# A change to a kernel

A Trainium2 kernel in Tile for eight cores. Each change is traced through the code before it is run; then its result is given, and at the end why.

## The inputs

From the reference program:

~~~python
kernel_name = 'mk_macaron_d1_jaxref_r8_179046'
~~~

The reference program's inputs, by name, type and shape, before any split over the cores:

~~~text
L0_attn_x: bfloat16 [8, 512, 128]
L0_attn_W_qkv: bfloat16 [128, 384]
L0_attn_b_qkv: bfloat16 [384]
L0_attn_W_out: bfloat16 [128, 128]
L0_attn_b_out: bfloat16 [128]
L0_ffn_gate_w: bfloat16 [64, 128]
L0_ffn_gate_b: bfloat16 [64]
L0_ffn_w1: bfloat16 [64, 88, 128]
L0_ffn_w2: bfloat16 [64, 128, 88]
L0_ffn_w3: bfloat16 [64, 88, 128]
L0_ffn_ws1: bfloat16 [176, 128]
L0_ffn_ws2: bfloat16 [128, 176]
L0_ffn_ws3: bfloat16 [176, 128]
~~~

## The kernel

This version passes the check below.

~~~python
import numpy as np
import ml_dtypes
from concourse import mybir, bass, masks
AF = mybir.ActivationFunctionType
ALU = mybir.AluOpType
AX = mybir.AxisListType
BF = mybir.dt.bfloat16
F16 = mybir.dt.float16
F32 = mybir.dt.float32
I16 = mybir.dt.int16
U16 = mybir.dt.uint16
ALLC = ("core_a", "core_b", "hbm")
GROUPS = [list(range(8))]
def input_shard_spec():
    return {
        "L0_attn_x": (ALLC, None, None),
        "L0_ffn_w1": (ALLC, None, None),
        "L0_ffn_w2": (ALLC, None, None),
        "L0_ffn_w3": (ALLC, None, None),
    }
def _consts():
    p = np.arange(128)[:, None]
    m = np.arange(128)[None, :]
    c256 = np.arange(256)[None, :]
    bf = {}
    bf["ident"] = (p == m) * 1.0
    bf["lt"] = (p < m) * 1.0 - 1024.0 * (p == m)
    for b in range(2):
        q = p + 128 * b
        bf["pfx%d" % b] = ((q % 8) == (c256 % 8)) * (q // 8 < c256 // 8) * 1.0
    bf["cmask"] = (p <= m) * 1.0
    bf["negm"] = (p > m) * -1.0e30
    bf["blk"] = (p // 8 == np.arange(144)[None, :] // 9) * 1.0
    he = np.arange(32)[None, :]
    bf["diag"] = (p % 8 == he % 8) * 1.0
    bf["ones"] = np.ones((128, 128))
    h16 = {}
    h16["v"] = (c256 // 8) * 128 + p - 2048.0
    h16["sel1"] = (p // 8 == m % 16) * 1.0
    h16["ident16"] = (p == m) * 1.0
    f = {}
    f["rm"] = ((p // 8) % 4 == np.arange(4)[None, :]) * 1.0
    chh = np.arange(32)[None, :]
    f["m2"] = (((chh // 2) % 4 == (p % 64) // 16) & (chh % 2 == p // 64)) * 1.0
    f["rb"] = 1.0 - ((p % 64) - 32.0) ** 2
    y = np.arange(4096)[None, :]
    ca = ((p % 64) == y // 64) * np.where(p < 64, 2.0 * ((y % 64) - 32.0), -1.0)
    def pack(d, dt):
        off, o, arrs = {}, 0, []
        for k, a in d.items():
            w = a.shape[1]
            off[k] = (o, w)
            arrs.append(a)
            pad = (-w) % 4
            if pad:
                arrs.append(np.zeros((128, pad)))
            o += w + pad
        return np.ascontiguousarray(np.concatenate(arrs, 1)).astype(dt), off
    return pack(bf, ml_dtypes.bfloat16), pack(h16, np.float16), pack(f, np.float32), np.ascontiguousarray(ca).astype(np.float16)
def kernel(tc, ins, outs):
    nc = tc.nc
    (abf, obf), (a16, o16), (af, of), aca = _consts()
    s_q = 8.0 ** -0.5
    with (
        tc.tile_pool(name="cst", bufs=1) as cst,
        tc.tile_pool(name="wk", bufs=2) as wk,
        tc.tile_pool(name="sm", bufs=4) as sm,
        tc.tile_pool(name="ps", bufs=1, space=bass.MemoryType.PSUM) as psp,
    ):
        cnt = [0]
        def ps(tag, shape, dt=F32):
            n = {"c": 3, "b": 1, "o": 1}[tag]
            cnt[0] += 1
            return psp.tile(shape, dt, tag=tag, bufs=n, name="ps%d" % cnt[0])
        warm = cst.tile([128, 1], F32, name="warm")
        nc.vector.memset(warm[:], 0.0)
        nc.scalar.activation(warm[:], warm[:], AF.Tanh)
        mh = cst.tile([128, 4], F32, name="mh")
        nc.vector.memset(mh[:], -0.5)
        x0 = cst.tile([128, 4, 128], BF, name="x0")
        xv = ins["L0_attn_x"][:, :, :].rearrange("o (j p) d -> p (o j) d", p=128)
        nc.sync.dma_start(out=x0[:, 0:2, :], in_=xv[:, 0:2, :])
        nc.scalar.dma_start(out=x0[:, 2:4, :], in_=xv[:, 2:4, :])
        gw = cst.tile([64, 128], BF, name="gw")
        nc.scalar.dma_start(out=gw[:], in_=ins["L0_ffn_gate_w"][:, :])
        cb_t = cst.tile([128, abf.shape[1]], BF, name="cb_t")
        nc.sync.dma_start(out=cb_t[:], in_=nc.inline_tensor(abf, name="cst_bf16")[:, :])
        gbb = cst.tile([128, 64], BF, name="gbb")
        nc.scalar.dma_start(out=gbb[:], in_=ins["L0_ffn_gate_b"][:].unsqueeze(0).broadcast_to([128, 64]))
        cf_t = cst.tile([128, af.shape[1]], F32, name="cf_t")
        nc.sync.dma_start(out=cf_t[:], in_=nc.inline_tensor(af, name="cst_f32")[:, :])
        ch_t = cst.tile([128, a16.shape[1]], F16, name="ch_t")
        nc.sync.dma_start(out=ch_t[:], in_=nc.inline_tensor(a16, name="cst_f16")[:, :])
        def CB(k):
            o, w = obf[k]
            return cb_t[:, o:o + w]
        def CH(k):
            o, w = o16[k]
            return ch_t[:, o:o + w]
        def CF(k):
            o, w = of[k]
            return cf_t[:, o:o + w]
        ws1n = cst.tile([88, 2, 128], BF, name="ws1n")
        nc.sync.dma_start(out=ws1n[:], in_=ins["L0_ffn_ws1"][:, :].rearrange("(s i) d -> i s d", i=88))
        ws3n = cst.tile([88, 2, 128], BF, name="ws3n")
        nc.sync.dma_start(out=ws3n[:], in_=ins["L0_ffn_ws3"][:, :].rearrange("(s i) d -> i s d", i=88))
        ws2n = cst.tile([128, 176], BF, name="ws2n")
        nc.sync.dma_start(out=ws2n[:], in_=ins["L0_ffn_ws2"][:, :])
        w1n = cst.tile([88, 8, 128], BF, name="w1n")
        nc.sync.dma_start(out=w1n[:], in_=ins["L0_ffn_w1"][:, :, :].rearrange("e i d -> i e d"))
        w3n = cst.tile([88, 8, 128], BF, name="w3n")
        nc.sync.dma_start(out=w3n[:], in_=ins["L0_ffn_w3"][:, :, :].rearrange("e i d -> i e d"))
        w2n = cst.tile([128, 8, 88], BF, name="w2n")
        nc.sync.dma_start(out=w2n[:], in_=ins["L0_ffn_w2"][:, :, :].rearrange("e d i -> d e i"))
        ca_t = cst.tile([128, 4096], F16, name="ca_t")
        nc.sync.dma_start(out=ca_t[:], in_=nc.inline_tensor(aca, name="cst_ca")[:, :])
        wqkv = cst.tile([128, 384], BF, name="wqkv")
        nc.sync.dma_start(out=wqkv[:], in_=ins["L0_attn_W_qkv"][:, :])
        wo = cst.tile([128, 128], BF, name="wo")
        nc.sync.dma_start(out=wo[:], in_=ins["L0_attn_W_out"][:, :])
        bq = cst.tile([128, 2], BF, name="bq")
        nc.sync.dma_start(out=bq[:], in_=ins["L0_attn_b_qkv"][0:256].rearrange("(s p) -> p s", p=128), allow_slow_non_contiguous=True)
        brow = cst.tile([1, 256], BF, name="brow")
        nc.sync.dma_start(out=brow[:, 0:128], in_=ins["L0_attn_b_qkv"][256:384].unsqueeze(0))
        nc.sync.dma_start(out=brow[:, 128:256], in_=ins["L0_attn_b_out"][:].unsqueeze(0))
        idf = cst.tile([128, 128], F32, name="idf")
        masks.make_identity(nc, idf[:])
        identb = CB("ident")
        v1 = cst.tile([128, 4, 16, 9], BF, name="v1")
        nc.gpsimd.memset(v1[:], 1.0)
        xbig = cst.tile([128, 3 * 4096], BF, name="xbig")
        xall = xbig[:, 4096:8192]
        yall = cst.tile([128, 8, 4, 128], BF, name="yall")
        Amat = cst.tile([128, 32, 512], BF, name="Amat")
        gwT = cst.tile([128, 64], F32, name="gwT")
        bqs = cst.tile([128, 6], F32, name="bqs")
        epsf = 1e-4
        wts = {}
        def prep_shared():
            ws1T = cst.tile([128, 2, 88], BF, name="ws1T")
            ws3T = cst.tile([128, 2, 88], BF, name="ws3T")
            ws2T = cst.tile([88, 2, 128], BF, name="ws2T")
            t = ps("c", [128, 4, 88], BF)
            for s in range(2):
                nc.tensor.transpose(t[:, s, :], ws1n[:, s, :], identb[0:88, 0:88])
                nc.tensor.transpose(t[:, 2 + s, :], ws3n[:, s, :], identb[0:88, 0:88])
            nc.scalar.copy(ws1T[:], t[:, 0:2, :])
            nc.scalar.copy(ws3T[:], t[:, 2:4, :])
            t = ps("c", [88, 2, 128], BF)
            for s in range(2):
                nc.tensor.transpose(t[:, s, :], ws2n[:, s * 88:(s + 1) * 88], identb)
            nc.scalar.mul(ws2T[:], t[:], 0.25)
            wts["s"] = (ws1T, ws3T, ws2T)
        def prep_experts():
            w1T = cst.tile([128, 8, 88], BF, name="w1T")
            w3T = cst.tile([128, 8, 88], BF, name="w3T")
            w2T = cst.tile([88, 8, 128], BF, name="w2T")
            for src, dst in ((w1n, w1T), (w3n, w3T)):
                t = ps("c", [128, 8, 88], BF)
                for e in range(8):
                    nc.tensor.transpose(t[:, e, :], src[:, e, :], identb[0:88, 0:88])
                nc.scalar.copy(dst[:], t[:])
            t = ps("c", [88, 8, 128], BF)
            for e in range(8):
                nc.tensor.transpose(t[:, e, :], w2n[:, e, :], identb)
            nc.scalar.copy(w2T[:], t[:])
            wts["e"] = (w1T, w3T, w2T)
            nc.vector.tensor_scalar(bqs[:, 0:1], bq[:, 0:1], s_q, float(-np.log(s_q)), op0=ALU.mult, op1=ALU.add)
            nc.vector.tensor_scalar(bqs[:, 1:2], bq[:, 0:1], epsf / s_q, None, op0=ALU.add)
            nc.vector.tensor_copy(bqs[:, 2:3], bq[:, 1:2])
            nc.vector.tensor_scalar(bqs[:, 3:4], bq[:, 1:2], epsf, None, op0=ALU.add)
        def layernorm(xs, outs_):
            n = len(xs)
            mv = sm.tile([128, n, 2], F32, name="mv%d" % n)
            rs = sm.tile([128, n], F32, name="rs%d" % n)
            for i in range(n):
                st = sm.tile([128, 6], F32, name="st")
                nc.vector.bn_stats(st[:], xs[i])
                nc.vector.bn_aggr(mv[:, i, :], st[:])
            ve = sm.tile([128, n], F32, name="ve%d" % n)
            nc.vector.tensor_scalar(ve[:], mv[:, :, 1], 1e-5, None, op0=ALU.add)
            nc.gpsimd.tensor_tensor(rs[:], ve[:], mh[:, 0:n], op=ALU.pow)
            for i in range(n):
                nc.vector.tensor_scalar(outs_[i], xs[i], mv[:, i, 0:1], rs[:, i:i + 1], op0=ALU.subtract, op1=ALU.mult)
        def exchange(tag, out_ap, in_ap, pat, kind):
            with tc.collective(replica_groups=GROUPS, shared_outs=[out_ap], sems=1, stream=tag) as cc:
                (recv,) = cc.sems
                inc = cc.remote_dma_broadcast_einops(out_ap, in_ap, remote_sem=recv, **{kind: pat})
                cc.wait_inc(recv, inc, acquire=[out_ap])
        def ffn(xin, xTb, xT32, xout, emit, post):
            exchange("big", xall.rearrange("p (r f) -> p r f", r=8), xTb[:], "R p f -> S p R f", "repeat")
            if "s" not in wts:
                t = ps("b", [128, 64], BF)
                nc.tensor.transpose(t[:], gw[:], identb[0:64, 0:64])
                nc.vector.tensor_copy(gwT[:], t[:])
            lg = ps("b", [128, 4, 64])
            for j in range(4):
                nc.tensor.matmul(lg[:, j, :], lhsT=xT32[:, j * 128:(j + 1) * 128], rhs=gwT[:], start=True, stop=True)
            mx = sm.tile([128, 4], F32, name="mx")
            nc.vector.tensor_reduce(mx[:], lg[:], axis=AX.X, op=ALU.max)
            ex = wk.tile([128, 4, 64], F32, name="ex")
            nc.vector.tensor_tensor(ex[:], lg[:], mx[:].unsqueeze(2).broadcast_to([128, 4, 64]), op=ALU.subtract)
            nc.scalar.activation(ex[:], ex[:], AF.Exp)
            if "s" not in wts:
                prep_shared()
            ws1T, ws3T, ws2T = wts["s"]
            sums = sm.tile([128, 4], F32, name="sums")
            nc.vector.tensor_reduce(sums[:], ex[:], axis=AX.X, op=ALU.add)
            rsm = sm.tile([128, 4], F32, name="rsm")
            nc.vector.reciprocal(rsm[:], sums[:])
            sel = wk.tile([128, 4, 64], F32, name="sel")
            m8 = sm.tile([128, 4, 8], F32, name="m8")
            msend = wk.tile([128, 8, 4, 8], BF, name="msend")
            wsend = wk.tile([128, 8, 4, 8], BF, name="wsend")
            for j in range(4):
                nc.vector.scalar_tensor_tensor(sel[:, j, :], ex[:, j, :], rsm[:, j:j + 1], gbb[:], op0=ALU.mult, op1=ALU.add)
                nc.vector.max(m8[:, j, :], sel[:, j, :])
                nc.vector.tensor_scalar(msend[:, :, j, :], sel[:, j, :].rearrange("p (s e) -> p s e", s=8), m8[:, j, 5:6], None, op0=ALU.is_ge)
            mrx = wk.tile([128, 256], BF, name="mrx")
            exchange("m", mrx[:].rearrange("p (r f) -> p r f", r=8), msend[:].rearrange("p s j e -> p s (j e)"), "R p S f -> S p R f", "rearrange")
            rq = sm.tile([128, 4], F32, name="rq")
            nc.vector.tensor_scalar(rq[:], rsm[:], 0.25, None, op0=ALU.mult)
            for j in range(4):
                nc.vector.scalar_tensor_tensor(wsend[:, :, j, :], ex[:, j, :].rearrange("p (s e) -> p s e", s=8), rq[:, j:j + 1], msend[:, :, j, :], op0=ALU.mult, op1=ALU.mult)
            wrx = wk.tile([128, 256], BF, name="wrx")
            exchange("w", wrx[:].rearrange("p (r f) -> p r f", r=8), wsend[:].rearrange("p s j e -> p s (j e)"), "R p S f -> S p R f", "rearrange")
            hs = wk.tile([88, 2, 512], BF, name="hs")
            def shared(s):
                AB = ps("c", [88, 2, 512])
                nc.tensor.matmul(AB[:, 0, :], lhsT=ws1T[:, s, :], rhs=xTb[:], start=True, stop=True)
                nc.tensor.matmul(AB[:, 1, :], lhsT=ws3T[:, s, :], rhs=xTb[:], start=True, stop=True)
                th = wk.tile([88, 512], BF, name="ths")
                nc.scalar.activation(th[:], AB[:, 0, :], AF.Tanh, scale=0.5)
                nc.vector.scalar_tensor_tensor(th[:], th[:], 1.0, AB[:, 0, :], op0=ALU.add, op1=ALU.mult)
                nc.vector.tensor_tensor(hs[:, s, :], th[:], AB[:, 1, :], op=ALU.mult)
            shared(0)
            if "e" not in wts:
                prep_experts()
            w1T, w3T, w2T = wts["e"]
            pt = ps("b", [128, 260])
            pos, tt = pt[:, 0:256], pt[:, 256:258]
            for b in range(2):
                nc.tensor.matmul(tt[:, b:b + 1], lhsT=mrx[:, b * 128:(b + 1) * 128], rhs=CB("ones")[:, 0:1], start=True, stop=True)
            tot = sm.tile([128, 2], BF, name="tot")
            nc.vector.tensor_copy(tot[:], tt)
            nc.tensor.matmul(pos, lhsT=CB("lt"), rhs=mrx[:], start=True, stop=False)
            for b in range(2):
                nc.tensor.matmul(pos, lhsT=tot[:, b:b + 1].broadcast_to([128, 128]), rhs=CB("pfx%d" % b), start=False, stop=(b == 1))
            P = wk.tile([128, 256], I16, name="P")
            nc.vector.tensor_scalar(P[:], pos, 1024.0, None, op0=ALU.add)
            us = wk.tile([128, 256], BF, name="us")
            nc.gpsimd.tensor_scalar(us[:], P[:], -32, 32, op0=ALU.add, op1=ALU.min)
            urx = wk.tile([128, 256], BF, name="urx")
            exchange("v", urx[:].rearrange("p (r f) -> p r f", r=8), us[:].rearrange("p (s f) -> p s f", s=8), "R p S f -> S p R f", "rearrange")
            lo = wk.tile([128, 256], I16, name="lo")
            hi = wk.tile([128, 256], I16, name="hi")
            nc.vector.tensor_scalar(lo[:], P[:], 15, None, op0=ALU.bitwise_and)
            nc.vector.tensor_scalar(hi[:], P[:], 0x7FF0, None, op0=ALU.bitwise_and)
            LO = wk.tile([128, 32, 16, 8], BF, name="LO")
            HI = wk.tile([128, 4, 256], BF, name="HI")
            HV = wk.tile([128, 4, 256], F16, name="HV")
            HW = wk.tile([128, 4, 256], BF, name="HW")
            for l in range(16):
                nc.vector.tensor_scalar(LO[:, :, l, :], lo[:].rearrange("p (t e) -> p t e", e=8), float(l), None, op0=ALU.is_equal)
            for h in range(4):
                nc.vector.tensor_scalar(HI[:, h, :], hi[:], float(16 * h), None, op0=ALU.is_equal)
            tk = ps("b", [128, 32])
            for b in range(2):
                bs = slice(b * 128, b * 128 + 128)
                nc.vector.tensor_tensor(HV[:, :, bs], HI[:, :, bs], CH("v")[:, bs].unsqueeze(1).broadcast_to([128, 4, 128]), op=ALU.mult)
                for T in range(b * 16, b * 16 + 16):
                    nc.tensor.matmul(tk[:], lhsT=LO[:, T, :, :].rearrange("p l e -> p (l e)"), rhs=HV[:, :, T * 8:(T + 1) * 8], start=(T == 0), stop=(T == 31))
            dm = wk.tile([128, 4, 8], F16, name="dm")
            nc.vector.tensor_tensor(dm[:].rearrange("p h e -> p (h e)"), tk[:], CB("diag"), op=ALU.mult)
            ixp = ps("b", [128, 8, 4])
            nc.tensor.matmul(ixp[:], lhsT=CH("sel1"), rhs=dm[:].rearrange("p h e -> p e h"), start=True, stop=True)
            idx = wk.tile([128, 33], U16, name="idx")
            nc.vector.memset(idx[:, 32:33], 0)
            nc.vector.tensor_scalar(idx[:, 0:32], ixp[:].rearrange("p e h -> p (e h)"), 2048.0, None, op0=ALU.add)
            xg = wk.tile([128, 516], BF, name="xg")
            nc.gpsimd.indirect_copy(xg[:], xall, idx[:], i_know_this_is_slow=True)
            U = wk.tile([128, 4, 2, 64], F16, name="U")
            uv = urx[:].rearrange("p (s j e) -> p j s e", s=8, j=4)
            nc.scalar.copy(U[:, :, 0, :].rearrange("p j (s e) -> p j s e", s=8), uv)
            nc.scalar.activation(U[:, :, 1, :].rearrange("p j (s e) -> p j s e", s=8), uv, AF.Square)
            vt = ps("c", [128, 512], F16)
            for j in range(4):
                nc.tensor.transpose(vt[:, j * 128:(j + 1) * 128], U[:, j, :, :].rearrange("p a e -> p (a e)"), CH("ident16"))
            VR = wk.tile([128, 512], F16, name="VR")
            nc.scalar.copy(VR[:], vt[:])
            def build(k, on_act):
                t = ps("c", [128, 2, 512])
                for i in range(2):
                    q = 2 * k + i
                    nc.tensor.matmul(t[:, i, :], lhsT=ca_t[:, q * 128:(q + 1) * 128], rhs=VR[:], start=True, stop=True)
                if on_act:
                    nc.scalar.activation(Amat[:, 2 * k:2 * k + 2, :], t[:], AF.Relu, bias=CF("rb")[:, 0:1])
                else:
                    nc.vector.tensor_scalar(Amat[:, 2 * k:2 * k + 2, :], t[:], CF("rb")[:, 0:1], 0.0, op0=ALU.add, op1=ALU.max)
            nc.vector.tensor_tensor(HW[:], HI[:], wrx[:].unsqueeze(1).broadcast_to([128, 4, 256]), op=ALU.mult)
            wq = ps("b", [128, 32])
            for T in range(32):
                nc.tensor.matmul(wq[:], lhsT=LO[:, T, :, :].rearrange("p l e -> p (l e)"), rhs=HW[:, :, T * 8:(T + 1) * 8], start=(T == 0), stop=(T == 31))
            dw = wk.tile([128, 32], F16, name="dw")
            nc.vector.tensor_tensor(dw[:], wq[:], CB("diag"), op=ALU.mult)
            build(0, True)
            wsp = ps("b", [128, 32])
            nc.tensor.matmul(wsp[:], lhsT=CH("sel1"), rhs=dw[:], start=True, stop=True)
            wm = wk.tile([128, 4, 4, 2], F32, name="wm")
            nc.vector.tensor_tensor(wm[:], wsp[:].rearrange("p (h c g) -> p c h g", h=4, c=4), CF("m2").rearrange("p (c h g) -> p c h g", c=4, h=4), op=ALU.mult)
            W = sm.tile([128, 4], F32, name="W")
            nc.vector.tensor_reduce(W[:], wm[:].rearrange("p c h g -> p c (h g)"), axis=AX.X, op=ALU.add)
            for k in range(1, 6):
                build(k, k % 2 == 0)
            shared(1)
            AB = ps("c", [88, 2, 512])
            for e in range(8):
                sl = slice(e * 64, e * 64 + 64)
                nc.tensor.matmul(AB[:, 0, sl], lhsT=w1T[:, e, :], rhs=xg[:, sl], start=True, stop=True)
                nc.tensor.matmul(AB[:, 1, sl], lhsT=w3T[:, e, :], rhs=xg[:, sl], start=True, stop=True)
            th = wk.tile([88, 512], BF, name="th")
            hh = wk.tile([88, 512], BF, name="hh")
            Y = ps("b", [128, 4, 128])
            yb = wk.tile([128, 4, 128], BF, name="yb")
            for q in range(2):
                sl = slice(q * 256, q * 256 + 256)
                nc.scalar.activation(th[:, sl], AB[:, 0, sl], AF.Tanh, scale=0.5)
                nc.vector.scalar_tensor_tensor(th[:, sl], th[:, sl], 1.0, AB[:, 0, sl], op0=ALU.add, op1=ALU.mult)
                nc.vector.tensor_tensor(hh[:, sl], th[:, sl], AB[:, 1, sl], op=ALU.mult)
                for e in range(q * 4, q * 4 + 4):
                    r = 64 * (e % 2)
                    nc.tensor.matmul(Y[r:r + 64, e // 2, :], lhsT=hh[:, e * 64:e * 64 + 64], rhs=w2T[:, e, :], start=True, stop=True)
                for c in (2 * q, 2 * q + 1):
                    if c % 2:
                        nc.scalar.mul(yb[:, c, :], Y[:, c, :], W[:, c:c + 1])
                    else:
                        nc.vector.tensor_scalar(yb[:, c, :], Y[:, c, :], W[:, c:c + 1], None, op0=ALU.mult)
            exchange("big", yall[:].rearrange("p r c d -> p r (c d)"), yb[:].rearrange("p c d -> p (c d)"), "R p f -> S p R f", "repeat")
            for k in range(6, 16):
                build(k, k % 2 == 0)
            O = ps("o", [128, 4, 128])
            for j in range(4):
                js = slice(j * 128, j * 128 + 128)
                for s in range(2):
                    nc.tensor.matmul(O[:, j, :], lhsT=hs[:, s, js], rhs=ws2T[:, s, :], start=(s == 0), stop=False)
                for q in range(32):
                    nc.tensor.matmul(O[:, j, :], lhsT=Amat[:, q, js], rhs=yall[:, q // 4, q % 4, :], start=False, stop=(q == 31))
                nc.vector.tensor_tensor(xout[:, j, :], xin[:, j, :], O[:, j, :], op=ALU.add)
                emit(j)
                if j:
                    post(j - 1)
            post(3)
        x1 = cst.tile([128, 4, 128], F32, name="x1")
        xn = cst.tile([128, 4, 128], F32, name="xn")
        hn = cst.tile([128, 4, 128], BF, name="hn")
        hT = cst.tile([128, 512], BF, name="hT")
        qf = cst.tile([128, 512], BF, name="qf")
        kf = cst.tile([128, 512], BF, name="kf")
        qm = cst.tile([128, 4, 512], BF, name="qm")
        kt = cst.tile([128, 4, 128], BF, name="kt")
        def features(hf):
            sl = slice(hf * 256, hf * 256 + 256)
            z2 = ps("c", [128, 2, 512])
            for i, dst in ((0, qf), (1, kf)):
                z = z2[:, i, 0:256]
                nc.tensor.matmul(z, lhsT=wqkv[:, i * 128:(i + 1) * 128], rhs=hT[:, sl], start=True, stop=True)
            zv = ps("b", [128, 2, 128])
            for c in range(2):
                cs = slice((hf * 2 + c) * 128, (hf * 2 + c) * 128 + 128)
                nc.tensor.matmul(zv[:, c, :], lhsT=hT[:, cs], rhs=wqkv[:, 256:384], start=True, stop=False)
                nc.tensor.matmul(zv[:, c, :], lhsT=CB("ones")[0:1, :], rhs=brow[:, 0:128], start=False, stop=True)
            for i, dst in ((0, qf), (1, kf)):
                z = z2[:, i, 0:256]
                sc = s_q if i == 0 else 1.0
                e_ = wk.tile([128, 256], BF, name="e_")
                r_ = wk.tile([128, 256], BF, name="r_")
                nc.scalar.activation(e_[:], z, AF.Exp, scale=sc, bias=bqs[:, 2 * i:2 * i + 1])
                nc.vector.tensor_scalar(r_[:], z, bqs[:, 2 * i + 1:2 * i + 2], epsf / sc, op0=ALU.add, op1=ALU.max)
                nc.vector.scalar_tensor_tensor(dst[:, sl], e_[:], 1.0 / sc, r_[:], op0=ALU.min, op1=ALU.add)
            for r in range(4):
                nc.vector.tensor_scalar(qm[:, r, sl], qf[:, sl], CF("rm")[:, r:r + 1], None, op0=ALU.mult)
            nc.scalar.copy(v1[:, hf * 2:hf * 2 + 2, :, 0:8], zv[:].rearrange("p c (h f) -> p c h f", h=16))
            kp = ps("b", [128, 2, 128], BF)
            for c in range(2):
                cs = slice((hf * 2 + c) * 128, (hf * 2 + c) * 128 + 128)
                nc.tensor.transpose(kp[:, c, :], kf[:, cs], identb)
            nc.scalar.copy(kt[:, hf * 2:hf * 2 + 2, :], kp[:])
        tpa = {}
        def post1(j):
            if j % 2 == 0:
                tpa[0] = ps("c", [128, 256], BF)
            nc.tensor.transpose(tpa[0][:, (j % 2) * 128:(j % 2) * 128 + 128], hn[:, j, :], identb)
            if j % 2:
                nc.scalar.copy(hT[:, (j - 1) * 128:(j + 1) * 128], tpa[0][:])
                features(j // 2)
        xT32 = cst.tile([128, 512], F32, name="xT32")
        xTb = cst.tile([128, 512], BF, name="xTb")
        tp = ps("c", [128, 512])
        for g in range(2):
            layernorm([x0[:, j, :] for j in (2 * g, 2 * g + 1)], [xn[:, j, :] for j in (2 * g, 2 * g + 1)])
            for j in (2 * g, 2 * g + 1):
                nc.tensor.transpose(tp[:, j * 128:(j + 1) * 128], xn[:, j, :], idf[:])
            sl = slice(g * 256, g * 256 + 256)
            nc.scalar.copy(xTb[:, sl], tp[:, sl])
            nc.vector.tensor_copy(xT32[:, sl], tp[:, sl])
        ffn(x0, xTb, xT32, x1, lambda j: layernorm([x1[:, j, :]], [hn[:, j, :]]), post1)
        x2 = cst.tile([128, 4, 128], F32, name="x2")
        stp = ps("b", [128, 3, 144])
        for c in range(3):
            for cp in range(c + 1):
                nc.tensor.matmul(stp[:, c, :], lhsT=kt[:, cp, :], rhs=v1[:, cp, :, :], start=(cp == 0), stop=(cp == c))
        stt = wk.tile([128, 3, 144], BF, name="stt")
        nc.vector.tensor_tensor(stt[:], stp[:], CB("blk").unsqueeze(1).broadcast_to([128, 3, 144]), op=ALU.mult)
        oT = wk.tile([128, 4, 128], BF, name="oT")
        x2T32 = cst.tile([128, 512], F32, name="x2T32")
        x2Tb = cst.tile([128, 512], BF, name="x2Tb")
        def scores(c):
            cs = slice(c * 128, c * 128 + 128)
            Ss = [ps("c", [128, 2, 4, 128]) for _ in range(2)]
            for g in range(4):
                gp = slice(g * 32, g * 32 + 32)
                nc.tensor.matmul(Ss[g // 2][:, g % 2], lhsT=kf[gp, cs], rhs=qm[gp, :, cs], start=True, stop=(g < 2))
            for g in range(2):
                nc.tensor.matmul(Ss[1][:, g], lhsT=identb, rhs=CB("negm").unsqueeze(1).broadcast_to([128, 4, 128]), start=False, stop=True)
            sb = wk.tile([128, 16, 128], BF, name="sS")
            nc.vector.tensor_tensor(sb[:, 0:8, :], Ss[0][:].rearrange("p g h q -> p (g h) q"), CB("cmask").unsqueeze(1).broadcast_to([128, 8, 128]), op=ALU.mult)
            nc.scalar.activation(sb[:, 8:16, :], Ss[1][:].rearrange("p g h q -> p (g h) q"), AF.Relu)
            return sb
        def finish(c, sb):
            cs = slice(c * 128, c * 128 + 128)
            O = ps("o" if c % 2 else "b", [128, 400])
            Oh = O[:, 0:144].rearrange("p (h f) -> p h f", h=16)
            for h in range(16):
                nc.tensor.matmul(Oh[:, h, :], lhsT=sb[:, h, :], rhs=v1[:, c, h, :], start=(h == 0), stop=(c == 0 and h == 15))
            if c:
                nc.tensor.matmul(O[:, 0:144], lhsT=qf[:, cs], rhs=stt[:, c - 1, :], start=False, stop=True)
            dn = sm.tile([128, 16], F32, name="dn")
            nc.vector.tensor_scalar(dn[:], Oh[:, :, 8], 1e-6 / s_q, None, op0=ALU.add)
            nc.vector.reciprocal(dn[:], dn[:])
            on = wk.tile([128, 16, 8], BF, name="on")
            nc.vector.tensor_tensor(on[:], Oh[:, :, 0:8], dn[:].unsqueeze(2).broadcast_to([128, 16, 8]), op=ALU.mult)
            return O, on
        def project(c, O, on):
            tpo = ps("c", [128, 128], BF)
            nc.tensor.transpose(tpo[:], on[:].rearrange("p h f -> p (h f)"), identb)
            nc.scalar.copy(oT[:, c, :], tpo[:])
            pr = O[:, 256:384]
            nc.tensor.matmul(pr, lhsT=oT[:, c, :], rhs=wo[:], start=True, stop=False)
            nc.tensor.matmul(pr, lhsT=CB("ones")[0:1, :], rhs=brow[:, 128:256], start=False, stop=True)
            nc.vector.tensor_tensor(x2[:, c, :], x1[:, c, :], pr, op=ALU.add)
            layernorm([x2[:, c, :]], [xn[:, c, :]])
        def trans(c):
            t = ps("c", [128, 128])
            nc.tensor.transpose(t[:], xn[:, c, :], idf[:])
            sl = slice(c * 128, c * 128 + 128)
            nc.scalar.copy(x2Tb[:, sl], t[:])
            nc.vector.tensor_copy(x2T32[:, sl], t[:])
        sbs = scores(0)
        for c in range(4):
            O, on = finish(c, sbs)
            if c < 3:
                sbs = scores(c + 1)
            project(c, O, on)
            if c:
                trans(c - 1)
        trans(3)
        x3 = cst.tile([128, 4, 128], BF, name="x3")
        fall = cst.tile([128, 4, 8, 128], BF, name="fall")
        ov = outs[0][:, :, :].rearrange("r (j p) d -> j p r d", p=128)
        def emit(j):
            exchange("o%d" % j, fall[:, j, :, :], x3[:, j, :], "R p f -> S p R f", "repeat")
            nc.sync.dma_start(out=ov[j], in_=fall[:, j, :, :])
        ffn(x2, x2Tb, x2T32, x3, emit, lambda j: None)
~~~

## The check

Each version is built for the chip and then run in the instruction-level simulator with its race detector on. The run must end, and the outputs must be finite and agree with the reference within bounds. A version can fail by a data race, a semaphore race, a deadlock, NaN or inf, wrong values, a read of memory that it has not written, or a refusal by the build. The simulator fills memory that was never written with NaN and refuses most reads of bytes that still belong to an earlier tile. Tile gives a tile its slot at its first write; tiles of one tag take their slots in the order in which the code first writes them, while other ready work may be reordered; a deadlock over slots is found when the kernel is built.

## Change 1, to the kernel above

~~~diff
--- before.py
+++ after.py
@@ -66,6 +66,7 @@
         tc.tile_pool(name="wk", bufs=2) as wk,
         tc.tile_pool(name="sm", bufs=4) as sm,
         tc.tile_pool(name="ps", bufs=1, space=bass.MemoryType.PSUM) as psp,
+        tc.manual_schedule(engines={mybir.EngineType.PE, mybir.EngineType.Activation, mybir.EngineType.DVE, mybir.EngineType.SP}),
     ):
         cnt = [0]
         def ps(tag, shape, dt=F32):
@@ -112,8 +113,6 @@
         nc.sync.dma_start(out=w3n[:], in_=ins["L0_ffn_w3"][:, :, :].rearrange("e i d -> i e d"))
         w2n = cst.tile([128, 8, 88], BF, name="w2n")
         nc.sync.dma_start(out=w2n[:], in_=ins["L0_ffn_w2"][:, :, :].rearrange("e d i -> d e i"))
-        ca_t = cst.tile([128, 4096], F16, name="ca_t")
-        nc.sync.dma_start(out=ca_t[:], in_=nc.inline_tensor(aca, name="cst_ca")[:, :])
         wqkv = cst.tile([128, 384], BF, name="wqkv")
         nc.sync.dma_start(out=wqkv[:], in_=ins["L0_attn_W_qkv"][:, :])
         wo = cst.tile([128, 128], BF, name="wo")
@@ -123,6 +122,7 @@
         brow = cst.tile([1, 256], BF, name="brow")
         nc.sync.dma_start(out=brow[:, 0:128], in_=ins["L0_attn_b_qkv"][256:384].unsqueeze(0))
         nc.sync.dma_start(out=brow[:, 128:256], in_=ins["L0_attn_b_out"][:].unsqueeze(0))
+        ca_t = cst.tile([128, 4096], F16, name="ca_t")
         idf = cst.tile([128, 128], F32, name="idf")
         masks.make_identity(nc, idf[:])
         identb = CB("ident")
@@ -130,12 +130,17 @@
         nc.gpsimd.memset(v1[:], 1.0)
         xbig = cst.tile([128, 3 * 4096], BF, name="xbig")
         xall = xbig[:, 4096:8192]
-        yall = cst.tile([128, 8, 4, 128], BF, name="yall")
+        yall = cst.tile([128, 2, 8, 256], BF, name="yall")
         Amat = cst.tile([128, 32, 512], BF, name="Amat")
         gwT = cst.tile([128, 64], F32, name="gwT")
         bqs = cst.tile([128, 6], F32, name="bqs")
         epsf = 1e-4
         wts = {}
+        zrow = cst.tile([1, 512], BF, name="zrow")
+        nc.vector.memset(zrow[:], 0.0)
+        nl = cst.tile([128, 16], F32, name="nl")
+        for l in range(14, 16):
+            nc.vector.memset(nl[:, l:l + 1], -float(l))
         def prep_shared():
             ws1T = cst.tile([128, 2, 88], BF, name="ws1T")
             ws3T = cst.tile([128, 2, 88], BF, name="ws3T")
@@ -188,11 +193,10 @@
                 inc = cc.remote_dma_broadcast_einops(out_ap, in_ap, remote_sem=recv, **{kind: pat})
                 cc.wait_inc(recv, inc, acquire=[out_ap])
         def ffn(xin, xTb, xT32, xout, emit, post):
-            exchange("big", xall.rearrange("p (r f) -> p r f", r=8), xTb[:], "R p f -> S p R f", "repeat")
-            if "s" not in wts:
-                t = ps("b", [128, 64], BF)
-                nc.tensor.transpose(t[:], gw[:], identb[0:64, 0:64])
-                nc.vector.tensor_copy(gwT[:], t[:])
+            first = "s" not in wts
+            exchange("x", xall.rearrange("p (r f) -> p r f", r=8), xTb[:], "R p f -> S p R f", "repeat")
+            if first:
+                nc.sync.dma_start(out=ca_t[:], in_=nc.inline_tensor(aca, name="cst_ca")[:, :])
             lg = ps("b", [128, 4, 64])
             for j in range(4):
                 nc.tensor.matmul(lg[:, j, :], lhsT=xT32[:, j * 128:(j + 1) * 128], rhs=gwT[:], start=True, stop=True)
@@ -201,27 +205,26 @@
             ex = wk.tile([128, 4, 64], F32, name="ex")
             nc.vector.tensor_tensor(ex[:], lg[:], mx[:].unsqueeze(2).broadcast_to([128, 4, 64]), op=ALU.subtract)
             nc.scalar.activation(ex[:], ex[:], AF.Exp)
-            if "s" not in wts:
+            if first:
                 prep_shared()
             ws1T, ws3T, ws2T = wts["s"]
             sums = sm.tile([128, 4], F32, name="sums")
             nc.vector.tensor_reduce(sums[:], ex[:], axis=AX.X, op=ALU.add)
             rsm = sm.tile([128, 4], F32, name="rsm")
             nc.vector.reciprocal(rsm[:], sums[:])
+            sc = wk.tile([128, 4, 64], F32, name="sc")
+            nc.vector.tensor_tensor(sc[:], ex[:], rsm[:].unsqueeze(2).broadcast_to([128, 4, 64]), op=ALU.mult)
             sel = wk.tile([128, 4, 64], F32, name="sel")
+            nc.vector.tensor_tensor(sel[:], sc[:], gbb[:].unsqueeze(1).broadcast_to([128, 4, 64]), op=ALU.add)
             m8 = sm.tile([128, 4, 8], F32, name="m8")
+            for j in range(4):
+                nc.vector.max(m8[:, j, :], sel[:, j, :])
             msend = wk.tile([128, 8, 4, 8], BF, name="msend")
             wsend = wk.tile([128, 8, 4, 8], BF, name="wsend")
-            for j in range(4):
-                nc.vector.scalar_tensor_tensor(sel[:, j, :], ex[:, j, :], rsm[:, j:j + 1], gbb[:], op0=ALU.mult, op1=ALU.add)
-                nc.vector.max(m8[:, j, :], sel[:, j, :])
-                nc.vector.tensor_scalar(msend[:, :, j, :], sel[:, j, :].rearrange("p (s e) -> p s e", s=8), m8[:, j, 5:6], None, op0=ALU.is_ge)
+            nc.vector.tensor_tensor(msend[:].rearrange("p s j e -> p j s e"), sel[:].rearrange("p j (s e) -> p j s e", s=8), m8[:, :, 5:6].unsqueeze(3).broadcast_to([128, 4, 8, 8]), op=ALU.is_ge)
             mrx = wk.tile([128, 256], BF, name="mrx")
             exchange("m", mrx[:].rearrange("p (r f) -> p r f", r=8), msend[:].rearrange("p s j e -> p s (j e)"), "R p S f -> S p R f", "rearrange")
-            rq = sm.tile([128, 4], F32, name="rq")
-            nc.vector.tensor_scalar(rq[:], rsm[:], 0.25, None, op0=ALU.mult)
-            for j in range(4):
-                nc.vector.scalar_tensor_tensor(wsend[:, :, j, :], ex[:, j, :].rearrange("p (s e) -> p s e", s=8), rq[:, j:j + 1], msend[:, :, j, :], op0=ALU.mult, op1=ALU.mult)
+            nc.vector.scalar_tensor_tensor(wsend[:].rearrange("p s j e -> p j s e"), sc[:].rearrange("p j (s e) -> p j s e", s=8), 0.25, msend[:].rearrange("p s j e -> p j s e"), op0=ALU.mult, op1=ALU.mult)
             wrx = wk.tile([128, 256], BF, name="wrx")
             exchange("w", wrx[:].rearrange("p (r f) -> p r f", r=8), wsend[:].rearrange("p s j e -> p s (j e)"), "R p S f -> S p R f", "rearrange")
             hs = wk.tile([88, 2, 512], BF, name="hs")
@@ -233,16 +236,16 @@
                 nc.scalar.activation(th[:], AB[:, 0, :], AF.Tanh, scale=0.5)
                 nc.vector.scalar_tensor_tensor(th[:], th[:], 1.0, AB[:, 0, :], op0=ALU.add, op1=ALU.mult)
                 nc.vector.tensor_tensor(hs[:, s, :], th[:], AB[:, 1, :], op=ALU.mult)
-            shared(0)
-            if "e" not in wts:
+            if first:
                 prep_experts()
             w1T, w3T, w2T = wts["e"]
+            shared(0)
             pt = ps("b", [128, 260])
             pos, tt = pt[:, 0:256], pt[:, 256:258]
             for b in range(2):
                 nc.tensor.matmul(tt[:, b:b + 1], lhsT=mrx[:, b * 128:(b + 1) * 128], rhs=CB("ones")[:, 0:1], start=True, stop=True)
             tot = sm.tile([128, 2], BF, name="tot")
-            nc.vector.tensor_copy(tot[:], tt)
+            nc.scalar.copy(tot[:], tt)
             nc.tensor.matmul(pos, lhsT=CB("lt"), rhs=mrx[:], start=True, stop=False)
             for b in range(2):
                 nc.tensor.matmul(pos, lhsT=tot[:, b:b + 1].broadcast_to([128, 128]), rhs=CB("pfx%d" % b), start=False, stop=(b == 1))
@@ -260,10 +263,24 @@
             HI = wk.tile([128, 4, 256], BF, name="HI")
             HV = wk.tile([128, 4, 256], F16, name="HV")
             HW = wk.tile([128, 4, 256], BF, name="HW")
-            for l in range(16):
-                nc.vector.tensor_scalar(LO[:, :, l, :], lo[:].rearrange("p (t e) -> p t e", e=8), float(l), None, op0=ALU.is_equal)
+            lov = lo[:].rearrange("p (t e) -> p t e", e=8)
+            for l in range(14, 16):
+                sq = wk.tile([128, 256], BF, name="sq")
+                nc.scalar.activation(sq[:], lo[:], AF.Square, bias=nl[:, l:l + 1])
+                nc.scalar.activation(LO[:, :, l, :], sq[:].rearrange("p (t e) -> p t e", e=8), AF.Relu, scale=-1.0, bias=1.0)
+            for l in range(14):
+                nc.vector.tensor_scalar(LO[:, :, l, :], lov, float(l), None, op0=ALU.is_equal)
             for h in range(4):
                 nc.vector.tensor_scalar(HI[:, h, :], hi[:], float(16 * h), None, op0=ALU.is_equal)
+            U = wk.tile([128, 4, 2, 64], F16, name="U")
+            uv = urx[:].rearrange("p (s j e) -> p j s e", s=8, j=4)
+            nc.scalar.copy(U[:, :, 0, :].rearrange("p j (s e) -> p j s e", s=8), uv)
+            nc.scalar.activation(U[:, :, 1, :].rearrange("p j (s e) -> p j s e", s=8), uv, AF.Square)
+            vt = ps("c", [128, 512], F16)
+            for j in range(4):
+                nc.tensor.transpose(vt[:, j * 128:(j + 1) * 128], U[:, j, :, :].rearrange("p a e -> p (a e)"), CH("ident16"))
+            VR = wk.tile([128, 512], F16, name="VR")
+            nc.scalar.copy(VR[:], vt[:])
             tk = ps("b", [128, 32])
             for b in range(2):
                 bs = slice(b * 128, b * 128 + 128)
@@ -279,16 +296,8 @@
             nc.vector.tensor_scalar(idx[:, 0:32], ixp[:].rearrange("p e h -> p (e h)"), 2048.0, None, op0=ALU.add)
             xg = wk.tile([128, 516], BF, name="xg")
             nc.gpsimd.indirect_copy(xg[:], xall, idx[:], i_know_this_is_slow=True)
-            U = wk.tile([128, 4, 2, 64], F16, name="U")
-            uv = urx[:].rearrange("p (s j e) -> p j s e", s=8, j=4)
-            nc.scalar.copy(U[:, :, 0, :].rearrange("p j (s e) -> p j s e", s=8), uv)
-            nc.scalar.activation(U[:, :, 1, :].rearrange("p j (s e) -> p j s e", s=8), uv, AF.Square)
-            vt = ps("c", [128, 512], F16)
-            for j in range(4):
-                nc.tensor.transpose(vt[:, j * 128:(j + 1) * 128], U[:, j, :, :].rearrange("p a e -> p (a e)"), CH("ident16"))
-            VR = wk.tile([128, 512], F16, name="VR")
-            nc.scalar.copy(VR[:], vt[:])
-            def build(k, on_act):
+            def build(n, on_act):
+                k = 2 * n if n < 8 else 2 * (n - 8) + 1
                 t = ps("c", [128, 2, 512])
                 for i in range(2):
                     q = 2 * k + i
@@ -297,22 +306,27 @@
                     nc.scalar.activation(Amat[:, 2 * k:2 * k + 2, :], t[:], AF.Relu, bias=CF("rb")[:, 0:1])
                 else:
                     nc.vector.tensor_scalar(Amat[:, 2 * k:2 * k + 2, :], t[:], CF("rb")[:, 0:1], 0.0, op0=ALU.add, op1=ALU.max)
+            build(0, True)
             nc.vector.tensor_tensor(HW[:], HI[:], wrx[:].unsqueeze(1).broadcast_to([128, 4, 256]), op=ALU.mult)
             wq = ps("b", [128, 32])
             for T in range(32):
                 nc.tensor.matmul(wq[:], lhsT=LO[:, T, :, :].rearrange("p l e -> p (l e)"), rhs=HW[:, :, T * 8:(T + 1) * 8], start=(T == 0), stop=(T == 31))
+            build(1, True)
             dw = wk.tile([128, 32], F16, name="dw")
             nc.vector.tensor_tensor(dw[:], wq[:], CB("diag"), op=ALU.mult)
-            build(0, True)
             wsp = ps("b", [128, 32])
             nc.tensor.matmul(wsp[:], lhsT=CH("sel1"), rhs=dw[:], start=True, stop=True)
+            build(2, True)
             wm = wk.tile([128, 4, 4, 2], F32, name="wm")
             nc.vector.tensor_tensor(wm[:], wsp[:].rearrange("p (h c g) -> p c h g", h=4, c=4), CF("m2").rearrange("p (c h g) -> p c h g", c=4, h=4), op=ALU.mult)
             W = sm.tile([128, 4], F32, name="W")
             nc.vector.tensor_reduce(W[:], wm[:].rearrange("p c h g -> p c (h g)"), axis=AX.X, op=ALU.add)
-            for k in range(1, 6):
-                build(k, k % 2 == 0)
+            build(3, False)
+            build(4, True)
             shared(1)
+            build(5, True)
+            build(6, False)
+            build(7, True)
             AB = ps("c", [88, 2, 512])
             for e in range(8):
                 sl = slice(e * 64, e * 64 + 64)
@@ -325,26 +339,32 @@
             for q in range(2):
                 sl = slice(q * 256, q * 256 + 256)
                 nc.scalar.activation(th[:, sl], AB[:, 0, sl], AF.Tanh, scale=0.5)
+            for q in range(2):
+                sl = slice(q * 256, q * 256 + 256)
                 nc.vector.scalar_tensor_tensor(th[:, sl], th[:, sl], 1.0, AB[:, 0, sl], op0=ALU.add, op1=ALU.mult)
                 nc.vector.tensor_tensor(hh[:, sl], th[:, sl], AB[:, 1, sl], op=ALU.mult)
                 for e in range(q * 4, q * 4 + 4):
                     r = 64 * (e % 2)
                     nc.tensor.matmul(Y[r:r + 64, e // 2, :], lhsT=hh[:, e * 64:e * 64 + 64], rhs=w2T[:, e, :], start=True, stop=True)
                 for c in (2 * q, 2 * q + 1):
-                    if c % 2:
-                        nc.scalar.mul(yb[:, c, :], Y[:, c, :], W[:, c:c + 1])
-                    else:
-                        nc.vector.tensor_scalar(yb[:, c, :], Y[:, c, :], W[:, c:c + 1], None, op0=ALU.mult)
-            exchange("big", yall[:].rearrange("p r c d -> p r (c d)"), yb[:].rearrange("p c d -> p (c d)"), "R p f -> S p R f", "repeat")
-            for k in range(6, 16):
-                build(k, k % 2 == 0)
+                    nc.scalar.mul(yb[:, c, :], Y[:, c, :], W[:, c:c + 1])
+                exchange("y%d" % q, yall[:, q], yb[:, 2 * q:2 * q + 2, :].rearrange("p c d -> p (c d)"), "R p f -> S p R f", "repeat")
+            for n in range(8, 12):
+                build(n, n % 2 == 0)
             O = ps("o", [128, 4, 128])
-            for j in range(4):
-                js = slice(j * 128, j * 128 + 128)
+            nc.tensor.matmul(O[:], lhsT=zrow[:, 0:128], rhs=zrow[:], start=True, stop=False)
+            for j in range(4):
                 for s in range(2):
-                    nc.tensor.matmul(O[:, j, :], lhsT=hs[:, s, js], rhs=ws2T[:, s, :], start=(s == 0), stop=False)
-                for q in range(32):
-                    nc.tensor.matmul(O[:, j, :], lhsT=Amat[:, q, js], rhs=yall[:, q // 4, q % 4, :], start=False, stop=(q == 31))
+                    nc.tensor.matmul(O[:, j, :], lhsT=hs[:, s, j * 128:(j + 1) * 128], rhs=ws2T[:, s, :], start=False, stop=False)
+            def comb(j, hf, rr):
+                for r in rr:
+                    for i in range(2):
+                        nc.tensor.matmul(O[:, j, :], lhsT=Amat[:, 4 * r + 2 * hf + i, j * 128:(j + 1) * 128], rhs=yall[:, hf, r, i * 128:(i + 1) * 128], start=False, stop=(hf == 1 and r == 7 and i == 1))
+            for j in range(4):
+                comb(j, 0, range(8))
+                build(12 + j, j % 2 == 0)
+            for j in range(4):
+                comb(j, 1, range(8))
                 nc.vector.tensor_tensor(xout[:, j, :], xin[:, j, :], O[:, j, :], op=ALU.add)
                 emit(j)
                 if j:
@@ -395,6 +415,9 @@
                 features(j // 2)
         xT32 = cst.tile([128, 512], F32, name="xT32")
         xTb = cst.tile([128, 512], BF, name="xTb")
+        tg = ps("b", [128, 64], BF)
+        nc.tensor.transpose(tg[:], gw[:], identb[0:64, 0:64])
+        nc.scalar.copy(gwT[:], tg[:])
         tp = ps("c", [128, 512])
         for g in range(2):
             layernorm([x0[:, j, :] for j in (2 * g, 2 * g + 1)], [xn[:, j, :] for j in (2 * g, 2 * g + 1)])
~~~

### Trace

1. Hunks in order.
- Pools: `tc.manual_schedule(...)` over PE, Activation, DVE, SP; Pool is not listed.
- `ca_t`: the tile stays in `cst`, and its DMA moves into the first `ffn`.
- `yall` becomes [128, 2, 8, 256]. New `zrow` [1,512] BF and `nl` [128,16] F32, columns 14 and 15 written.
- `ffn` head: stream "big" becomes "x"; the `gwT` transpose leaves; `ca_t` load guarded by `first`.
- Gating: new `sc`; `sel`, `msend`, `wsend` each become one instruction; `rq` goes.
- `prep_experts` before `shared(0)`; `tot` copied on ScalarE.
- LO: l=14,15 on ScalarE through `sq`; U/vt/VR move earlier.
- `build(n)` renumbers k; builds are interleaved; all `yb` scalings go to ScalarE.
- "big" for y becomes "y0" and "y1"; O opens with a zero matmul; `comb` replaces the q loop.
- `tg` (tag "b") and `gwT` move before the first layernorm.

2. Manual order. Question: can code order on four engines close a cycle over PSUM slots? Tag "b" has one slot. Its order is tg, then per ffn lg, pt, tk, ixp, wq, wsp, Y. Each last read precedes the next first write in the text: `nc.scalar.copy(gwT[:], tg[:])` before lg; `tot` and `P` before tk; `dm` before ixp; `idx` before wq; `dw` before `matmul(wsp...)`; `wm` before Y; the four `yb` scalings before features' zv, and zv is copied before kp. Then stp, and finish(0), finish(2): O of c=0 is last read in `project(0)`, and the next "b" write is in finish(2). No cycle.

3. Tag "c", three slots of two banks (4 KiB), so 6+1+1 = 8 banks. A build tile is read by one relu right after its two matmuls. vt is copied to VR before `build(0, True)`. The expert AB is written after build(7) and last read in the q=1 pass, before build(8). In scores two tiles are live, then project takes one and trans one: at most two live at once. `tpa[0]` is first written in `post(0)`, inside j=1, and read in post(1), before features takes z2. Tag "o": ffn's O is finished at `post(3)` before finish(1) takes it, and finish(3) ends before the second ffn. Closed.

4. SP order. `ca_t` is issued after the x exchange in text, on SP with no operand wait of its own. The first reader is `lhsT=ca_t[:, q*128:...]` in build(0), after. In the second ffn `first` is false because `wts["s"]` exists, and `ca_t` keeps its bytes. `ov[j]` DMAs wait for `fall[:, j]`, acquired by `cc.wait_inc`. No later SP instruction is needed by an earlier one.

5. `gwT`: written by `nc.scalar.copy(gwT[:], tg[:])` from gw and identb, both loaded earlier, before `ffn(x0...)`. lg reads it in both calls. `first` is computed before `prep_shared` and `prep_experts`; both set `wts` before the lookups, and `shared(0)` reads only ws1T and ws3T.

6. Gating. sel = (ex*rsm)+gbb, the same fp32 order as before. `m8[:, :, 5:6]` [128,4,1], unsqueeze(3) gives [128,4,1,1], broadcast to [128,4,8,8]: the sixth largest per j, the same threshold. msend's view p j s e has steps 8, 32, 1. tensor_tensor already takes three free dims in `wm`, whose wsp view steps 2, 8, 1 cannot merge. wsend = sc*0.25*msend; multiplying by 0.25 is exact.

7. Is the 4-D scalar_tensor_tensor encodable? Output and in1 have free steps 8, 32, 1, which do not merge; in0 `sc` merges to one run of 256. The Trainium skill's page on DVE scalar operands names `s3s3d3_tt` as three 3-D patterns without immediates, and this instruction carries 0.25. Nothing there states the layout or dim limit of scalar_tensor_tensor. Its uses in the printed code have at most two free dims. This is a real open risk of a build refusal that no printed line settles either way.

8. ScalarE one-hots. lo is int16 in 0..15. `nl[:, l:l+1]` holds -14 or -15, memset before use. sq = (lo-l)^2: at most 196 for l=14 and 225 for l=15, integers under 256, so exact in BF. Relu(1-sq) is 1 at 0 and 0 otherwise. The DVE covers l=0..13; the two sets tile 0..15, so LO is fully written. `bias=1.0` is an immediate, which the ScalarE page allows. sq rotates through two slots. `tot` from PSUM on ScalarE is a legal read.

9. build numbering. n=0 gives k=0, Amat rows 0,1. n=3: k=6, rows 12,13. n=7: k=14, rows 28,29. n=8: k=1, rows 2,3. n=15: k=15, rows 30,31. Calls: 0..7 before the expert AB, 8..11 before O, 12..15 in the first j loop. `comb(j, 0, ...)` reads rows 4r and 4r+1, built by n=0..7. `comb(j, 1, ...)` reads 4r+2 and 4r+3, built by n=8..15, all issued before the second loop. No unwritten row.

10. y. yb columns 2q, 2q+1 go to `yall[:, q]` [128,8,256]; c=2*hf+i sits at `i*128`. The old pairing was Amat row q with yall[q//4, q%4]; the new 4r+2hf+i pairs with rank r, column 2hf+i. It is the same sum. y0 sends columns 0,1, which depend on Y[:, 0:2], written by e=0..3.

11. Accumulation bits. `matmul(O[:], zrow[:,0:128], zrow, start=True)` writes 512 fp32 columns on 128 partitions, one whole bank. Per the Trainium skill's PSUM page this clears the bits, then sets them on all it writes. Later start=False matmuls therefore add onto 0: 2 shared, 16 for half 0, 16 for half 1, per j. The stop flag falls at hf=1, r=7, i=1 for each j. No second start lies in that bank, so interleaving j loses nothing. DVE reads O[:, j] after its last matmul; the next comb writes the same bank, and Tile serializes same-bank accesses of two engines.

12. Cross-core reuse. Could ffn 2's x exchange overwrite a peer's xall while its indirect_copy still reads? A core reaches ffn 2 only after receiving y1 from every peer, and each peer's y1 derives from its own xg. For yall, second-call y needs all m masks, and a peer sends those after its first combine. Each stream carries one kind of transfer in the same order on every core.

13. cst sums to about 127,248 bytes, wk 2 x 39,392 = 78,784, sm about 2,304, padding about 100: roughly 208,400 against about 208 KiB. Spare is near 4.5 KB, with sc (2,048), sq (1,024), zrow and nl included. It fits.

14. Weighing. Values, slots, coverage of Amat and LO, and the zero-opened bank all close. The remaining doubt is step 7, a possible refusal of three free dims on scalar_tensor_tensor, not shown to be a rule. The riskiest new access is accumulation into O with interleaved j, closed by `matmul(O[:], lhsT=zrow[:, 0:128], rhs=zrow[:], start=True, stop=False)`. The forecast is a pass, with refusal as the main alternative.

Verdict before the run: it passes the check (chance of passing: 72 in 100).

### Result

The version was refused by the build.

~~~text
AssertionError: scalar_tensor_tensor: in1 lowers to [[256, 128], [8, 4], [32, 8], [1, 8]], which has 3 free dimensions of more than one element; the compiler back end takes at most two besides the partition dimension (contiguous dimensions merge: slice or rearrange the operand so that they do, or issue one scalar_tensor_tensor per outer index) (the compiler back end: "ScalarTensorTensor instruction requires 2D or 3D inputs")
~~~

## Trying a fix

Step 7 found it as a risk: in1, the `msend` view with steps 8, 32, 1 in the `wsend` instruction, keeps three free dimensions, and scalar_tensor_tensor takes two. Output shares them. One instruction per `j` leaves steps 32, 1; `msend`'s own three-dimensional write is a tensor_tensor, like `wm`.

~~~diff
--- before.py
+++ after.py
@@ -225,5 +225,6 @@
             mrx = wk.tile([128, 256], BF, name="mrx")
             exchange("m", mrx[:].rearrange("p (r f) -> p r f", r=8), msend[:].rearrange("p s j e -> p s (j e)"), "R p S f -> S p R f", "rearrange")
-            nc.vector.scalar_tensor_tensor(wsend[:].rearrange("p s j e -> p j s e"), sc[:].rearrange("p j (s e) -> p j s e", s=8), 0.25, msend[:].rearrange("p s j e -> p j s e"), op0=ALU.mult, op1=ALU.mult)
+            for j in range(4):
+                nc.vector.scalar_tensor_tensor(wsend[:, :, j, :], sc[:, j, :].rearrange("p (s e) -> p s e", s=8), 0.25, msend[:, :, j, :], op0=ALU.mult, op1=ALU.mult)
             wrx = wk.tile([128, 256], BF, name="wrx")
             exchange("w", wrx[:].rearrange("p (r f) -> p r f", r=8), wsend[:].rearrange("p s j e -> p s (j e)"), "R p S f -> S p R f", "rearrange")
~~~

Each operand now has free steps no worse than 32 and 1, the form that the passing version used, and the four instructions cover all of `wsend` with the same values. No tile is added, and DVE gains three instructions. The refusal may have hidden a later fault: the manual order on four engines, the ScalarE one-hots and the split y exchange have not yet run. That leaves a moderate risk beside a sure cure of the message. Chance of passing: 77 in 100.

The patched version stopped with an error in the simulator.

~~~text
concourse.bass_interp.WorkerFailure: Worker process crashed during simulation: 3 (exit code 1), 4 (exit code 1), 5 (exit code 1), 7 (exit code 1), 8 (exit code 1)
Worker 3 raised RuntimeError: I-686: start=False matmul into ps31_570 outside an open accumulation group in that PSUM bank (none started, already stopped, or the data belongs to another group): missing start=True?
(The other workers' errors are in this exception's `raised`, and on stderr.)
~~~

### A second try, on top of the first

The run shows the first fault gone and another that it hid. Counting the `ps` calls from `tg` makes the first ffn's `O` number 31. The zero matmul opens one group over its bank, and `comb(0, 1, range(8))` ends with stop=True. `comb(1, 1, range(8))` then adds with start=False in the closed bank; the likely failing matmul is its first. The `stop=(hf == 1 and r == 7 and i == 1)` flag set it off; a new start=True would clear the bits over the other partial sums. This repair keeps the group open until j=3 ends. No printed line shows that the simulator accepts a read inside an open group, so the adds move behind that stop; stopping at j=3 alone would leave three such reads.

~~~diff
--- before.py
+++ after.py
@@ -361,5 +361,5 @@
                 for r in rr:
                     for i in range(2):
-                        nc.tensor.matmul(O[:, j, :], lhsT=Amat[:, 4 * r + 2 * hf + i, j * 128:(j + 1) * 128], rhs=yall[:, hf, r, i * 128:(i + 1) * 128], start=False, stop=(hf == 1 and r == 7 and i == 1))
+                        nc.tensor.matmul(O[:, j, :], lhsT=Amat[:, 4 * r + 2 * hf + i, j * 128:(j + 1) * 128], rhs=yall[:, hf, r, i * 128:(i + 1) * 128], start=False, stop=(j == 3 and hf == 1 and r == 7 and i == 1))
             for j in range(4):
                 comb(j, 0, range(8))
@@ -367,4 +367,5 @@
             for j in range(4):
                 comb(j, 1, range(8))
+            for j in range(4):
                 nc.vector.tensor_tensor(xout[:, j, :], xin[:, j, :], O[:, j, :], op=ALU.add)
                 emit(j)
~~~

One start and one stop now enclose every matmul into the bank, and all four adds follow the stop, so no read meets an open group. The half split and the interleaved builds stay. Slot order is unchanged, since `post` still runs in the same order after the last build. What remains is what lies past this point: the attention, the second ffn and the cross-core reuse of buffers. Chance of passing: 84 in 100.

The patched version passed the check.

The run confirms one matmul group closed at j=3 with all four adds after it, and the per-`j` `wsend` calls; it was not run on a chip. For the check the patch cures both faults. It gives up overlap: the add, `emit` and `post` of j=0 now wait for the later `comb` calls. Whether the check accepts a read in an open group was not tested, so the deferral may be more order than needed.

## Why change 1 failed

The rule comes from the build: `scalar_tensor_tensor` takes at most two free dimensions of more than one element, counted after merging. Before the change one call per j kept to it.

The second rule comes from the simulator: in this kernel a start=False matmul needs an open accumulation group in its PSUM bank, and here the stop=True on the first slice, `O[:, 0, :]`, closed the group for the other slices of the bank. The message does not print the slice; the place is inferred from the code, and the passing patch agrees with it. Before the change each j opened and closed its own group in turn, with no other j's partial sum pending.

On a chip. The build refuses this version, so no program exists and nothing reaches a chip.

The trace in hindsight. Step 7 reached the first place and left the limit open; step 14 forecast a pass. Step 7 did note that the printed uses of `scalar_tensor_tensor` have at most two free dims. It did not weigh that the passing kernel looped over j for exactly this operation, while the three-dim forms printed there belong to `tensor_tensor` and, for `uv`, to ScalarE's copy and activation.

Step 6 took the legality of `msend` from `wm`, also a `tensor_tensor`; the build of the patched version bears that out.

Step 11 counted the starts and stopped there. It wrote "The stop flag falls at hf=1, r=7, i=1 for each j" and did not ask what the first of those four stops does to the adds that j=1 still has to make in the bank. Its account of the bits agrees with the Trainium skill's PSUM page, which also gives `last_mm` no observable effect on hardware and lets a synchronised read fall inside a group; the simulator's group rule is stricter. So moving the stop flag only satisfies the check, and a chip needs neither it nor the deferred adds. Step 14 repeated the gap: it called the zero-opened bank closed and step 7 the remaining doubt, and the simulator then refused that accumulation. Step 13's conclusion that the tiles fit is borne out; its byte total was not printed by any run.

To carry over. When per-index `scalar_tensor_tensor` calls are fused into one over a permuted view, write each operand's steps and counts after merging; more than two free dimensions of more than one element are refused, though `tensor_tensor` accepted such views here. When several sums share one start in a PSUM bank, count the stops as well: a stop on one sum can close the group for the others, and here the simulator wanted one stop, on the last matmul of that group.
